# A change to a kernel

A Trainium2 kernel in raw Bass. Each change is traced through the code before it is run; then its result is given, and at the end why.

## The inputs

From the reference program:

~~~python
kernel_name = 'mk_gnn_preln_d4_gnn_r8_c6f7a5'
~~~

The reference program's inputs, by name, type and shape:

~~~text
x: float32 [6250, 96]
src: int32 [200000]
dst: int32 [200000]
edge_attr_32: float32 [200000, 32]
L0_gnn_W_in: float32 [96, 96]
L0_gnn_b_in: float32 [96]
L0_gnn_gcn_W: float32 [3, 96, 96]
L0_gnn_gcn_b: float32 [3, 96]
L0_gnn_W_out: float32 [96, 96]
L0_gnn_b_out: float32 [96]
L1_gnn_W1: float32 [96, 96]
L1_gnn_b1: float32 [96]
L1_gnn_a1: float32 [1]
L1_gnn_W2: float32 [96, 96]
L1_gnn_b2: float32 [96]
L2_gnn_mW1: float32 [128, 96]
L2_gnn_mb1: float32 [96]
L2_gnn_mW2: float32 [96, 96]
L2_gnn_mb2: float32 [96]
L2_gnn_gW1: float32 [128, 96]
L2_gnn_gb1: float32 [96]
L2_gnn_gW2: float32 [96, 1]
L2_gnn_gb2: float32 [1]
L2_gnn_uW1: float32 [192, 96]
L2_gnn_ub1: float32 [96]
L2_gnn_uW2: float32 [96, 96]
L2_gnn_ub2: float32 [96]
L2_gnn_ln_g: float32 [96]
L2_gnn_ln_b: float32 [96]
L3_gnn_qW: float32 [96, 96]
L3_gnn_kW: float32 [96, 96]
L3_gnn_vW: float32 [96, 96]
~~~

## The kernel

This version passes the check below. Parts that the changes do not touch are left out, as marked.

~~~python
from contextlib import ExitStack
import numpy as np
import concourse.bass as bass
from concourse import mybir
F32 = mybir.dt.float32
BF16 = mybir.dt.bfloat16
I32 = mybir.dt.int32
ALU = mybir.AluOpType
ACT = mybir.ActivationFunctionType
AX_X = mybir.AxisListType.X
N = 6250
EDGES = 200000
D = 96
# ... lines 14 to 16 left out
P = 128
TILES = -(-N // P)
NPAD = TILES * P
FULL = N // P
REST = N - FULL * P
GRP = 4
GROUPS = -(-TILES // GRP)
CH = P
U = 14
ITER = -(-EDGES // (CH * 2 * U))
STEPS = ITER * 2 * U
E = CH * STEPS
# ... lines 29 to 36 left out
MW = D + 1
# ... lines 38 to 45 left out
WIN = 3 * P
SETS = 7
GRPS = TILES * P // GD
QG = GRPS // SETS
PER = P // GD
ROW = 392
# ... lines 52 to 57 left out
GW = 3 * D
BIASES = ["L0_gnn_b_in", "L0_gnn_b_out", "L1_gnn_b1", "L1_gnn_b2", "L2_gnn_mb1", "L2_gnn_gb1", "L2_gnn_mb2",
          "L2_gnn_ub1", "L2_gnn_ub2", "L2_gnn_ln_g", "L2_gnn_ln_b"]
WEIGHTS = ["W_in_T", "gcn_T0", "gcn_T1", "gcn_T2", "W_out_T", "L1_gnn_W1", "L1_gnn_W2", "mW1_x", "gW1_x",
           "L2_gnn_mW2", "uW1_x", "uW1_a", "L2_gnn_uW2", "L3_gnn_qW", "L3_gnn_kW", "L3_gnn_vW"]
C_ID, C_TRI, C_IOTA = 0, P, 2 * P
C_BEFORE = C_IOTA + GRP * P
C_TRASH = C_BEFORE + P
C_GRP = C_TRASH + 1
C_BOUND = C_GRP + GROUPS
# ... lines 68 to 74 stand in the diff
SLOTS = 4
MT = 7
# ... lines 77 to 90 left out
def build(nc, x, src, dst, row_heads, src_rows, dst_rows, edge_t, consts, weights, bias, gcn_b, scalars, gate_w, mg_edge, qk_w, out):
    def dram(name, shape, dt=F32):
        return nc.dram_tensor(name, shape, dt, kind="Internal").ap()
    table = dram("table", (NPAD, D))
# ... lines 95 to 105 left out
    def by_tile(ap):
        return ap.rearrange("(t p) f -> p t f", p=P)
    with ExitStack() as ctx:
# ... lines 109 to 112 left out
        def sem(name):
            return ctx.enter_context(nc.semaphore(name))
        X = sb("X", [P, TILES, D])
        H = sb("H", [P, TILES, D])
        T = sb("T", [P, TILES, D])
        VA = sb("VA", [P, TILES * (D + AW)])
        V = VA[:, 0:TILES * D].rearrange("p (t f) -> p t f", t=TILES)
        AGG = VA[:, TILES * D:].rearrange("p (t f) -> p t f", t=TILES)
        KV = VA[:, 0:TILES * 2 * D].rearrange("p (t f) -> p t f", t=TILES)
        GA = sb("GA", [P, 2 * ROOM * (GW + 2 * D)])
        G = GA[:, 0:2 * U * GW].rearrange("p (h u f) -> p h u f", h=2, u=U)
# ... lines 124 to 133 left out
        flags = sb("flags", [CH, 4])
        flag = sb("flag", [P, 1], I32)
        small = sb("small", [CH, 4, U * HEADS])
        C = sb("C", [P, C_W])
        W = sb("W", [D, len(WEIGHTS), D])
        B = sb("B", [P, len(BIASES) + 3, D])
# ... lines 140 to 142 left out
        hT = sb("hT", [D, 2, GRP * P])
        deg = sb("deg", [P, TILES])
# ... lines 145 to 147 left out
        st = sb("st", [P, 5, TILES])
# ... lines 149 to 155 left out
        g_flat = G[:, :, :, :].rearrange("p h u f -> p (h u f)")
        a_flat = GA[:, 2 * U * GW:]
        lo_bits = [a_flat[0:CH, h * U * P // 2:(h + 1) * U * P // 2].bitcast(BF16).rearrange("p (u f) -> p u f", u=U)
                   for h in (0, 1)]
        hi_bits = [g_flat[0:CH, h * 1024:h * 1024 + U * 64 // 2].bitcast(BF16).rearrange("p (u f) -> p u f", u=U)
                   for h in (0, 1)]
# ... lines 162 to 168 stand in the diff
        t_flat = T[:, :, :].rearrange("p t f -> p (t f)")
# ... lines 170 to 175 left out
        found = sets(va, E // ROW, ROW).bitcast(I32)
        win_at = E // ROW + SETS * ROW
        win_d = sets(va, win_at, WIN).bitcast(I32)
# ... lines 179 to 201 left out
        row_f = s_flat[0:QG, SETS:2 * SETS]
        base_f = s_flat[0:QG, 2 * SETS:3 * SETS]
        row_i = s_flat[0:QG, 3 * SETS:4 * SETS].bitcast(I32)
        base_i = s_flat[0:QG, 4 * SETS:5 * SETS].bitcast(I32)
# ... lines 206 to 232 left out
        after = SLOTS * HEADS * SB
# ... lines 234 to 237 left out
        p_tr = [ps(f"p_tr{k}", [P, 512]) for k in (0, 1)]
        p_mm = [ps(f"p_mm{k}", [P, 512]) for k in (0, 1)]
        p_c = [*p_tr, *p_mm]
        p_four = ps("p_e", [P, 4, 512])
        p_e = [p_four[:, k, :] for k in range(4)]
# ... lines 243 to 250 left out
        inputs_landed = sem("inputs_landed")
        keys_cleared = sem("keys_cleared")
        keys_landed = sem("keys_landed")
        flags_ready = sem("flags_ready")
        flags_summed = sem("flags_summed")
# ... lines 256 to 265 stand in the diff
        nodes_landed = sem("nodes_landed")
# ... lines 267 to 277 left out
        bd_cleared = sem("bd_cleared")
# ... lines 279 to 283 left out
        onehot_ready = sem("onehot_ready")
# ... lines 285 to 292 stand in the diff
        product = sem("product")
        product_used = sem("product_used")
# ... lines 295 to 346 left out
        def wait(eng, s, v):
            if not isinstance(v, int) or v > 0:
                eng.wait_ge(s, v)
        def first(i):
# ... lines 351 to 365 left out
        def both_ways(eng, way):
            eng.wait_ge(flag_ready, 1)
# ... lines 368 to 380 left out
        def across(b):
            return min(SB, NPAD - b * SB)
        def tiles_of(b):
            return range(GRP * b, min(GRP * b + GRP, TILES))
        def width(n):
            return D if n < CONVS else MW if n == GATE else AW
        def wait_scattered(eng, n, i, h):
            if not first(i):
                for a in range(ACCS):
                    eng.wait_ge(scattered[n][a], i * (32 * acc_steps(a)) + 16 * acc_steps(a) * (h - 1))
# ... lines 391 to 397 stand in the diff
        def _(sp):
            def load(to, of):
                sp.dma_start(to, of).then_inc(inputs_landed, 16)
            sp.dma_start(heads_i, row_heads.unsqueeze(0).to_broadcast((QG, E // ROW))).then_inc(consts_landed, 16)
            sp.dma_start(C[:, :], consts).then_inc(consts_landed, 16)
            sp.dma_start(real_d, dst_c).then_inc(keys_landed, 16)
# ... lines 404 to 419 stand in the diff
                                 g_flat[:, 0:AROWS // P * AW]).then_inc(zeros_landed, 16)
            def put_tables(k, *tables):
                for g in range(GROUPS):
                    sp.wait_ge(table_ready, (k - 1) * GROUPS + g + 1)
                    group = slice(GRP * g, min(GRP * g + GRP, TILES))
                    for to, of in tables:
                        sp.dma_start(by_tile(to)[:, group, :], of[:, group, :]).then_inc(table_stored, 16)
# ... lines 427 to 451 left out
            def place_nodes():
                by_set = "(s q k) -> q s k"
                sp.wait_ge(nodes_counted, 1)
                sp.dma_start(node_deg.rearrange(by_set, s=SETS, k=GD), deg_n).then_inc(nodes_stored, 16)
                sp.dma_start(node_ends.rearrange(by_set, s=SETS, k=GD), ends_n).then_inc(nodes_stored, 16)
# ... lines 457 to 533 left out
            def attention():
# ... lines 535 to 540 left out
                sp.dma_start(out[FULL * P:N, :], X[0:REST, FULL, :]).then_inc(out_stored, 16)
                sp.wait_ge(out_stored, 16 * GROUPS)
            def way(fast):
# ... lines 544 to 568 left out
                for k, piece in enumerate(pieces):
                    sp.wait_ge(out_ready, k + 1)
                    full = slice(piece.start, min(piece.stop, FULL))
                    sp.dma_start(by_tile(out[0:FULL * P, :])[:, full, :], X[:, full, :]).then_inc(out_stored, 16)
                sp.dma_start(out[FULL * P:N, :], X[0:REST, FULL, :]).then_inc(out_stored, 16)
                sp.wait_ge(out_stored, 16 * (PIECES + 1))
            both_ways(sp, way)
        @block.gpsimd
        def _(pool):
# ... lines 578 to 589 stand in the diff
                pool.wait_ge(sources_landed, 16)
                pool.wait_ge(table_stored, 16 * GROUPS * 2)
                for k in range(2 * ITER):
                    wait(pool, hidden_ready, BANKS * (k - 1))
# ... lines 594 to 635 left out
            def attention():
                pool.wait_ge(gelu_wanted, 1)
                pool.memset(Vt, 0.0).then_inc(values_cleared, 1)
                pool.tensor_copy(ident_b, C[:, C_ID:C_ID + P]).then_inc(values_cleared, 1)
# ... lines 640 to 647 left out
            def way(fast):
                if fast:
# ... lines 650 to 655 stand in the diff
                    scatter_pass(GATE, CONVS + 2)
                    scatter_pass(ATTEND, CONVS + 4)
            both_ways(pool, way)
        @block.tensor
        def _(pe):
# ... lines 661 to 670 stand in the diff
                    pe.wait_ge(onehot_ready, i * 2 + (1 + h))
                    for j in range(U):
# ... lines 673 to 679 left out
                    count(i, 1)
                count(ITER - 1, 0)
                count(ITER - 1, 1, last=True)
                pe.wait_ge(deg_ready, 1)
                pe.matmul(p_mm[0][:, 0:TILES], C[:, C_TRI:C_TRI + P], deg[:, :], start=True, stop=True)
                pe.matmul(p_mm[1][:, 0:TILES], C[:, C_TRI + P - 1:C_TRI + P].to_broadcast((P, P)), deg[:, :],
                          start=True, stop=True).then_inc(cum_ready, 1)
            def turn_lists():
                pe.wait_ge(lists_ready, 1)
                for k in range(2 * SETS):
                    wait(pe, lists_kept, k - 3)
# ... lines 691 to 694 left out
                pe.wait_ge(lists_kept, 2 * SETS)
            def count_pairs():
# ... lines 697 to 703 left out
                def count(d, b):
                    for g in range(PER):
# ... lines 706 to 711 left out
                        wait(pe, counts_moved, d * PER + (g + 1 - DEPTH))
                        for c in range(3):
                            r = (g * 3 + c) % (3 * DEPTH)
                            mm = pe.matmul(p_e[g % DEPTH][:, 0:KEYS], hot_lo[r], hot_key[r], start=c == 0, stop=c == 2)
                        mm.then_inc(counts_ready, 1)
# ... lines 717 to 727 stand in the diff
                    for t in range(GRP * g, min(GRP * g + GRP, TILES)):
                        o = (t - GRP * g) * P
                        mm = pe.transpose(p_tr[k % 2][0:D, o:o + P], h_in[:, t, 0:D], ident)
                    mm.then_inc(turned, 1)
                turn(0)
                for g in range(GROUPS):
                    if g + 1 < GROUPS:
                        turn(g + 1)
                    k = at["turn"] + g
                    pe.wait_ge(hT_ready, k + 1)
                    for tiles_in in bank_tiles(g, len(ws)):
                        wait(pe, product_used, at["mm"] - 1)
                        for j, t in enumerate(tiles_in):
                            o = t - GRP * g
                            mm = pe.matmul(p_mm[at["mm"] % 2][:, j * cols:(j + 1) * cols],
                                           hT[:, k % 2, o * P:(o + 1) * P], w_all, start=True, stop=True)
                        mm.then_inc(product, 1)
                        at["mm"] += 1
                at["turn"] += GROUPS
            def close():
                for g in range(GROUPS):
                    pe.wait_ge(open_ready, g + 1)
                    wait(pe, product_used, at["mm"] - 1)
# ... lines 751 to 754 left out
                    mm.then_inc(product, 1)
# ... lines 756 to 818 left out
            def dense_heads(h_in):
# ... lines 820 to 823 left out
                def turn(g):
                    k = at["turn"] + g
                    wait(pe, hT_ready, k - 1)
                    for t in tiles_of(g):
                        o = (t - GRP * g) * P
                        mm = pe.transpose(p_tr[k % 2][0:D, o:o + P], h_in[:, t, 0:D], ident)
                    mm.then_inc(turned, 1)
# ... lines 831 to 850 left out
            def attention():
# ... lines 852 to 862 left out
                def scores(n):
                    b, d = n // TILES, n % TILES
                    for e in (3, 0, 1, 2):
                        rows = slice(e * HW, (e + 1) * HW)
                        if e == 3:
                            wait(pe, exps_ready, 3 * (n - 1))
                            if b and d == LAG + 1:
                                pe.wait_ge(heads_used, b)
                        elif e != 1:
                            wait(pe, exps_ready, 3 * (n - 1) + 1 + e // 2)
                        to = p_e[e] if e < 3 else p_last[n % 2]
# ... lines 874 to 877 left out
                def values(n):
                    b, d = n // TILES, n % TILES
                    if d == 0:
                        wait(pe, heads_ready, b)
# ... lines 882 to 897 left out
                pe.wait_ge(product_used, at["mm"])
                pe.wait_ge(values_cleared, 3)
                steps = GROUPS * TILES
                for n in range(steps + LAG):
# ... lines 902 to 907 left out
                    if n < steps:
# ... lines 909 to 915 stand in the diff
                    elif n:
# ... lines 917 to 919 left out
                if fast:
# ... lines 921 to 929 stand in the diff
                convolution(3)
                dense(H, ["L1_gnn_W2"])
# ... lines 932 to 944 left out
                else:
                    dense(H, ["L3_gnn_qW", "L3_gnn_kW", "L3_gnn_vW"])
                    scatter_pass(ATTEND)
# ... lines 948 to 955 stand in the diff
                    act.wait_ge(lists_turned, k + 1)
                    act.activation(to.rearrange("p (q c) -> p c q", c=3),
                                   p_e[k % 4][:, 0:3 * QG].rearrange("p (c q) -> p c q", c=3), ACT.Copy
                                   ).then_inc(lists_kept, 1)
            def move_counts():
                def move(d, b):
                    to = blk[b].rearrange("p (s n) -> p s n", n=P)
# ... lines 963 to 967 left out
                    for g in range(PER):
                        act.wait_ge(counts_ready, d * PER + (g + 1))
                        act.activation(to[:, :, g * GD:(g + 1) * GD],
# ... lines 971 to 980 stand in the diff
                    group = slice(GRP * g, min(GRP * g + GRP, TILES))
                    act.activation(parts[:, group, 0, :], T[:, group, :], ACT.Copy).then_inc(cast_ready, 1)
                for g in range(GROUPS):
                    k = at["turn"]
                    act.wait_ge(turned, k + 1)
                    if g >= 2:
                        act.wait_ge(product, at["mm"] + products(g - 1, n_w))
                    cols = min(GRP, TILES - GRP * g) * P
                    act.activation(hT[:, k % 2, 0:cols], p_tr[k % 2][0:D, 0:cols], ACT.Copy).then_inc(hT_ready, 1)
                    at["turn"] += 1
                    if cast and g >= 2:
                        first_part(g - 2)
                if cast:
                    first_part(GROUPS - 2)
                    first_part(GROUPS - 1)
                at["mm"] += products(GROUPS, n_w)
            def gate(i, h, to):
                act.wait_ge(logit_ready, i * 2 + (1 + h))
                act.activation(to, small[:, 0, 0:U], ACT.Sigmoid, bias=sc[0:CH, 1:2]).then_inc(gate_ready, 1)
            def sum_pass():
                def body(i):
                    for h in (0, 1):
                        wait(act, sums_ready[h], i)
# ... lines 1004 to 1031 left out
            def dense_heads():
                for g in range(GROUPS):
                    k = at["turn"]
                    act.wait_ge(turned, k + 1)
                    if g >= 2:
                        act.wait_ge(product, at["mm"] + g - 1)
                    act.activation(hT[:, k % 2, 0:across(g)], p_tr[k % 2][0:D, 0:across(g)], ACT.Copy
                                   ).then_inc(hT_ready, 1)
# ... lines 1040 to 1044 left out
            def attention():
                for b in range(GROUPS):
                    for n in range(TILES * b, TILES * (b + 1)):
                        e = slot[n % SLOTS][:, :, 0:across(b)]
                        act.wait_ge(scores_ready, 2 * n + 1)
                        wait(act, summed, n - SLOTS + 1)
                        act.activation(e[:, 0:2, :], p_pair[:, :, 0:across(b)], ACT.Exp).then_inc(exps_ready, 1)
                        act.wait_ge(scores_ready, 2 * n + 2)
                        act.activation(e[:, 2, :], p_e[2][:, 0:across(b)], ACT.Exp).then_inc(exps_ready, 1)
                        act.activation(e[:, 3, :], p_last[n % 2][:, 0:across(b)], ACT.Exp).then_inc(exps_ready, 1)
# ... lines 1055 to 1057 left out
            def move_heads(b):
                act.wait_ge(summed, TILES * (b + 1))
                if b >= 2:
                    act.wait_ge(heads_turned, b - 1)
# ... lines 1062 to 1068 stand in the diff
                    elif n == 0:
                        move_counts()
# ... lines 1071 to 1078 stand in the diff
                dense()
                root()
                dense(cast=fast)
# ... lines 1082 to 1095 left out
                act.activation(T[:, :, :], T[:, :, :], ACT.Gelu).then_inc(gelu_nodes, 1)
# ... lines 1097 to 1107 left out
        def _(dve):
# ... lines 1109 to 1113 left out
            def bias_index(name):
                return BIASES.index(name) if name in BIASES else len(BIASES) + int(name)
            def per_feature(name):
# ... lines 1117 to 1124 stand in the diff
            dve.drain()
            dve.tensor_reduce(rank, below, AX_X, ALU.add)
# ... lines 1127 to 1133 stand in the diff
                              key_d[:, LAGS + 1:wide], ALU.is_equal)
            dve.drain()
            dve.tensor_reduce(flags[:, 0:1], t_flat[0:CH, 0:wide - 1], AX_X, ALU.max)
# ... lines 1137 to 1143 stand in the diff
            dve.tensor_reduce(rank, below_row, AX_X, ALU.add)
            dve.drain()
            dve.scalar_tensor_tensor(out=base_f, in0=row_f, scalar=float(ROW), in1=rank, op0=ALU.mult, op1=ALU.add)
# ... lines 1147 to 1153 stand in the diff
                              ALU.is_equal)
            dve.tensor_copy(lastg[:, 0:1], real_d[:, STEPS - 1:STEPS])
            dve.drain()
            dve.tensor_scalar(lastg[:, 1:GROUPS], C[0:CH, C_GRP + 1:C_GRP + GROUPS], lastg[:, 0:1], -1.0,
                              ALU.subtract, ALU.mult)
# ... lines 1159 to 1165 stand in the diff
            dve.tensor_scalar(place, place, float(GD), 1.0, ALU.min, ALU.add)
            dve.drain()
# ... lines 1168 to 1176 left out
            dve.tensor_scalar(ends_n, place_ends, -1.0, 0.0, ALU.add, ALU.max).then_inc(nodes_counted, 1)
            dve.tensor_reduce(flags[0:QG, 3:4], deg_n.rearrange("p s k -> p (s k)"), AX_X, ALU.add)
            dve.drain()
            dve.tensor_tensor(flags[0:QG, 2:3], flags[0:QG, 2:3], flags[0:QG, 3:4], ALU.subtract).then_inc(flags_ready, 1)
            dve.wait_ge(flags_summed, 1)
            dve.tensor_scalar(flag[:, :], p_mm[0][:, 0:1], float(E), None, ALU.add).then_inc(flag_ready, 1)
            dve.wait_ge(inputs_landed, 16 * n_inputs)
            def prepare_lists():
                dve.wait_ge(sources_found, 16 * SETS)
                dve.tensor_single_scalar(lo_i, win_s, P - 1, ALU.bitwise_and)
                dve.tensor_single_scalar(hi_i, win_s, 7, ALU.arith_shift_right)
# ... lines 1188 to 1193 left out
            def mark_pairs(bias_name, finish):
# ... lines 1195 to 1197 left out
                def mark(d, b):
# ... lines 1199 to 1203 left out
                    for g in range(PER):
                        if g % 2 == 0:
                            wait(dve, counts_ready, d * PER + (g + 2 - DEPTH))
# ... lines 1207 to 1218 left out
                dve.wait_ge(lists_kept, 2 * SETS)
# ... lines 1220 to 1239 stand in the diff
                dve.drain()
                rsqrt(1.0)
                dve.tensor_copy(dinv[:, :], st[:, 2, :])
            def degrees():
                dve.wait_ge(zeros_landed, 16 * ACCS)
                dve.wait_ge(sources_found, 16 * SETS)
                dve.tensor_single_scalar(dst_hi.bitcast(I32), real_d, 7, ALU.arith_shift_right)
                dve.tensor_single_scalar(dst_lo.bitcast(I32), real_d, P - 1, ALU.bitwise_and)
# ... lines 1248 to 1265 left out
                dve.tensor_copy(deg[:, :], p_e[0][:, 0:TILES]).then_inc(deg_ready, 1)
                dve.drain()
                invert_degrees()
                dve.wait_ge(cum_ready, 1)
                dve.tensor_copy(st[:, 4, :], p_mm[1][:, 0:TILES])
                dve.memset(st[:, 0, :], 1.0)
                dve.drain()
                dve.tensor_tensor_scan(st[:, 3, :], st[:, 0, :], st[:, 4, :], 0.0, ALU.mult, ALU.add)
                dve.drain()
                dve.tensor_tensor(st[:, 3, :], st[:, 3, :], st[:, 4, :], ALU.subtract)
                dve.drain()
                dve.tensor_tensor(st[:, 3, :], st[:, 3, :], p_mm[0][:, 0:TILES], ALU.add)
                dve.drain()
                dve.tensor_scalar(ends[:, :], st[:, 3, :], -1.0, 0.0, ALU.add, ALU.max)
                dve.drain()
            def moments(to, of, tmp, one):
                def pair(ap):
                    return ap.unsqueeze(2).to_broadcast([P, ap.shape[1], D])
# ... lines 1284 to 1295 left out
            def norm(to, of, tmp, relu=False, centred=False):
                if not centred:
                    moments(to, of, tmp, slice(0, TILES))
                rsqrt(1e-5)
                if relu:
                    dve.scalar_tensor_tensor(out=to[:, :, :], in0=to[:, :, :], scalar=0.0, in1=per_node(st[:, 2, :]),
                                             op0=ALU.max, op1=ALU.mult).then_inc(nodes_ready, 1)
                else:
                    dve.tensor_tensor(to[:, :, :], to[:, :, :], per_node(st[:, 2, :]), ALU.mult)
                dve.drain()
# ... lines 1306 to 1314 left out
            def dense(tos, ready=False, biases=None, factor=None, base=None, table=False,
                      split=None):
                if ready:
                    dve.sem_inc(nodes_ready, 1)
                for g in range(GROUPS):
                    for tiles_in in bank_tiles(g, len(tos)):
                        dve.wait_ge(product, at["mm"] + 1)
                        n_t = len(tiles_in)
                        group = slice(tiles_in.start, tiles_in.stop)
                        held = p_mm[at["mm"] % 2][:, 0:n_t * len(tos) * D].rearrange(
                            "p (t k f) -> p t k f", t=n_t, k=len(tos))
                        for k, to in enumerate(tos):
                            rows = held[:, :, k, :]
                            to = to[:, group, 0:D]
                            if biases:
                                bias_row = B[:, bias_index(biases[k]), :].unsqueeze(1).to_broadcast([P, n_t, D])
                                op = dve.tensor_tensor(to, rows, bias_row, ALU.add)
                            elif factor is not None:
                                op = dve.tensor_tensor(to, rows, factor[:, group].unsqueeze(2).to_broadcast(
                                    [P, n_t, D]), ALU.mult)
                            elif base is not None:
                                op = dve.tensor_tensor(to, rows, base[:, group, :], ALU.add)
                            else:
                                op = dve.tensor_copy(to, rows)
                        op.then_inc(product_used, 1)
                        at["mm"] += 1
                    if table:
                        dve.drain()
                        dve.sem_inc(table_ready, 1)
                    if split is not None and g:
                        split_group(g - 1, split)
                if split is not None:
                    split_group(GROUPS - 1, split)
                dve.drain()
# ... lines 1349 to 1392 left out
            def sum_pass():
# ... lines 1394 to 1417 left out
                for g in range(GROUPS):
                    if g + 1 < GROUPS:
                        open_nodes(g + 1)
                    n_t = min(GRP, TILES - GRP * g)
                    to = AGG[:, GRP * g:GRP * g + n_t, 0:MW]
# ... lines 1423 to 1427 left out
                    dve.tensor_tensor(to, to, p_mm[at["mm"] % 2][:, 0:n_t * MW].rearrange("p (t f) -> p t f", t=n_t),
                                      ALU.add).then_inc(product_used, 1)
# ... lines 1430 to 1476 left out
            def scatter_pass(n):
# ... lines 1478 to 1503 left out
                if n < ATTEND:
                    dve.memset(g_flat, 0.0).then_inc(zeros_wanted, 1)
            def dense_heads():
                dve.wait_ge(values_cleared, 3)
                for g in range(GROUPS):
                    n_t = len(tiles_of(g))
# ... lines 1510 to 1512 left out
                    dve.wait_ge(product, at["mm"] + 1)
                    dve.tensor_copy(Vt[:, GRP * g:GRP * g + n_t, :, 0:DH],
                                    p_mm[at["mm"] % 2][:, 0:n_t * D].rearrange("p (t e f) -> p t e f", t=n_t, e=HEADS)
                                    ).then_inc(product_used, 1)
                    at["mm"] += 1
            def finish_heads(b):
                n_t = len(tiles_of(b))
# ... lines 1520 to 1531 left out
                dve.tensor_tensor(of, of, done_t[:, 0:n_t, :], ALU.add).then_inc(out_ready, 1)
            def attention():
                for b in range(GROUPS):
                    for n in range(TILES * b, TILES * (b + 1)):
                        dve.wait_ge(mask_ready, n + 1)
                        for pair in (0, 1):
                            e = slot[n % SLOTS][:, 2 * pair:2 * pair + 2, 0:across(b)]
                            dve.wait_ge(clipped, 2 * n + pair + 1)
                            dve.tensor_tensor(e, e, p_mm[n % 2][:, 0:across(b)].unsqueeze(1).to_broadcast(
                                [P, 2, across(b)]), ALU.mult).then_inc(weighed, 1)
                        if b and n % TILES == LAG - 1:
# ... lines 1543 to 1549 stand in the diff
                        if n:
                            adjacency(n, bias_name, finish)
# ... lines 1552 to 1561 left out
                    finish(slice(0, TILES), T)
                def add_to_x(of):
                    dve.tensor_tensor(X[:, :, :], X[:, :, :], of, ALU.add)
# ... lines 1565 to 1578 stand in the diff
                def relu_step(of, tmp):
                    dve.scalar_tensor_tensor(out=H[:, of, :], in0=AGG[:, of, 0:D], scalar=0.0, in1=H[:, of, :],
                                             op0=ALU.max, op1=ALU.add)
                for n in range(3):
                    convolution(n, str(n), relu_step)
                    dve.drain()
                    dve.sem_inc(nodes_ready, 1)
# ... lines 1586 to 1594 left out
                dve.sem_inc(nodes_ready, 1)
# ... lines 1596 to 1615 left out
                dve.sem_inc(nodes_ready, 1)
# ... lines 1617 to 1640 left out
def kernel(**inputs):
# ... lines 1642 to 1651 left out
    src, dst = (np.concatenate([a[k], pads]) for k in ("src", "dst"))
# ... lines 1653 to 1678 left out
~~~

## The check

Each version is built for the chip and then run in the instruction-level simulator with its race detector on. The run must end, and the outputs must be finite and agree with the reference within bounds. A version can fail by a data race, a semaphore race, a deadlock, NaN or inf, wrong values, a read of memory that it has not written, or a refusal by the build. The simulator fills memory that was never written with NaN and refuses most reads of bytes that still belong to an earlier tile.

## Change 1, to the kernel above

~~~diff
--- before.py
+++ after.py
@@ -68,7 +68,7 @@
 C_W = C_BOUND + SETS
 CONVS = 5
 GATE, ATTEND = CONVS, CONVS + 1
-FAST_STAGES = 13
+FAST_STAGES = 12
 HW = 32
 SB = GRP * P
 LAG = 3
@@ -162,7 +162,8 @@
         h_flat = H[:, :, :].rearrange("p t f -> p (t f)")
         v_flat = V[:, :, :].rearrange("p t f -> p (t f)")
         wide = STEPS + 2 * LAGS
-        key_d = h_flat[0:CH, 0:wide].bitcast(I32)
+        key_d = a_flat[0:CH, SETS * WIN:SETS * WIN + wide].bitcast(I32)
+        normed = g_flat[:, 0:TILES * D].rearrange("p (t f) -> p t f", t=TILES)
         real_d = key_d[:, LAGS:LAGS + STEPS]
         r_flat = R[:, :, :, :].rearrange("p h u f -> p (h u f)")
         va = VA[:, :]
@@ -256,10 +257,9 @@
         flag_ready = sem("flag_ready")
         cleared = sem("cleared")
         consts_landed = sem("consts_landed")
-        rows_wanted = sem("rows_wanted")
-        rows_found = sem("rows_found")
-        windows_wanted = sem("windows_wanted")
-        windows_found = sem("windows_found")
+        nodes_in = sem("nodes_in")
+        finds_wanted = sem("finds_wanted")
+        dst_found = sem("dst_found")
         sources_found = sem("sources_found")
         nodes_counted = sem("nodes_counted")
         nodes_stored = sem("nodes_stored")
@@ -285,8 +285,8 @@
         onehot_used = sem("onehot_used")
         deg_ready = sem("deg_ready")
         cum_ready = sem("cum_ready")
-        root_wanted = sem("root_wanted")
-        root_ready = sem("root_ready")
+        stats_wanted = sem("stats_wanted")
+        stats_ready = sem("stats_ready")
         nodes_ready = sem("nodes_ready")
         turned = sem("turned")
         hT_ready = sem("hT_ready")
@@ -391,7 +391,8 @@
         pieces = [slice(TILES * k // PIECES, TILES * (k + 1) // PIECES) for k in range(PIECES)]
         at_batch = lambda i, h: bass.ds(i * (2 * U) + U * h, U)
         src_c, dst_c = (v.rearrange("(p s) -> p s", p=CH) for v in (src, dst))
-        n_inputs = 11
+        n_inputs = 9
+        stats_first = 3
         def stores(d, b):
             return 16 * (d // 2) if isinstance(d, int) else d * 8 + (-8 * b)
         @block.sync
@@ -404,16 +405,16 @@
             sp.wait_ge(keys_cleared, 2)
             sp.dma_start(key_d[1:CH, 0:LAGS], dst_c[0:CH - 1, STEPS - LAGS:STEPS]).then_inc(keys_landed, 16)
             sp.dma_start(key_d[0:CH - 1, LAGS + STEPS:wide], dst_c[1:CH, 0:LAGS]).then_inc(keys_landed, 16)
+            sp.wait_ge(bd_cleared, 2)
+            sp.dma_start(X[:, 0:FULL, :], by_tile(x[0:FULL * P, :])).then_inc(nodes_in, 16)
+            sp.dma_start(X[0:REST, FULL, :], x[FULL * P:N, :]).then_inc(nodes_in, 16)
             load(W[:, :, :], weights.rearrange("n i o -> i n o"))
             load(B[:, 0:len(BIASES), :], bias.unsqueeze(0).to_broadcast((P, len(BIASES), D)))
             load(B[:, len(BIASES):, :], gcn_b.unsqueeze(0).to_broadcast((P, 3, D)))
             load(gw2[:, :], gate_w.unsqueeze(0).to_broadcast((P, D)))
             load(sc[:, :], scalars.unsqueeze(0).to_broadcast((P, 2)))
-            sp.wait_ge(bd_cleared, 2)
             for a in range(EG):
                 load(BD[a * ED:(a + 1) * ED, a, :, :], mg_edge)
-            load(X[:, 0:FULL, :], by_tile(x[0:FULL * P, :]))
-            load(X[0:REST, FULL, :], x[FULL * P:N, :])
             def clear_sums():
                 for a in range(ACCS):
                     sp.dma_start(acc_d[a].rearrange("(p t) f -> p (t f)", p=P),
@@ -578,12 +579,12 @@
             def gather(to, of, at, s):
                 pool.indirect_dma_start(out=to, out_offset=None, in_=of,
                                         in_offset=bass.IndirectOffsetOnAxis(ap=at, axis=0)).then_inc(s, 16)
-            pool.wait_ge(rows_wanted, 1)
+            pool.wait_ge(finds_wanted, 1)
             for k in range(SETS):
-                gather(found[:, k, :], dst.rearrange("(r c) -> r c", c=ROW), row_i[:, k:k + 1], rows_found)
-            pool.wait_ge(windows_wanted, 1)
+                gather(found[:, k, :], dst.rearrange("(r c) -> r c", c=ROW), row_i[:, k:k + 1], dst_found)
+            pool.wait_ge(finds_wanted, 2)
             for k in range(SETS):
-                gather(win_d[:, k, :], dst.unsqueeze(1), base_i[:, k:k + 1], windows_found)
+                gather(win_d[:, k, :], dst.unsqueeze(1), base_i[:, k:k + 1], dst_found)
             for k in range(SETS):
                 gather(win_s[:, k, :], src.unsqueeze(1), base_i[:, k:k + 1], sources_found)
             def sum_pass():
@@ -650,6 +651,7 @@
                     sum_pass()
                     attention()
                 else:
+                    pool.wait_ge(hT_ready, GROUPS)
                     pool.memset(g_flat, 0.0).then_inc(cleared, 1)
                     for n in range(CONVS):
                         scatter_pass(n, n + 1)
@@ -661,10 +663,34 @@
             pe.wait_ge(inputs_landed, 16 * n_inputs)
             pe.wait_ge(consts_landed, 32)
             ident = C[:, C_ID:C_ID + P]
+            at = {}
+            def first_layer():
+                pe.wait_ge(nodes_ready, 1)
+                def turn(g):
+                    wait(pe, hT_ready, g - 1)
+                    for t in tiles_of(g):
+                        o = (t - GRP * g) * P
+                        mm = pe.transpose(p_tr[g % 2][0:D, o:o + P], normed[:, t, :], ident)
+                    mm.then_inc(turned, 1)
+                turn(0)
+                for g in range(GROUPS):
+                    if g + 1 < GROUPS:
+                        turn(g + 1)
+                    n_t = len(tiles_of(g))
+                    wait(pe, product_used, g - 1)
+                    to = p_mm[g % 2][:, 0:n_t * D]
+                    pe.matmul(to.rearrange("p (t f) -> p t f", t=n_t), C[0:1, C_TRI:C_TRI + P],
+                              B[0:1, BIASES.index("L0_gnn_b_in"), :].unsqueeze(1).to_broadcast([1, n_t, D]),
+                              start=True, stop=False)
+                    pe.wait_ge(hT_ready, g + 1)
+                    for o in range(n_t):
+                        mm = pe.matmul(to[:, o * D:(o + 1) * D], hT[:, g % 2, o * P:(o + 1) * P],
+                                       W[:, WEIGHTS.index("W_in_T"), :], start=False, stop=o == n_t - 1)
+                    mm.then_inc(product, 1)
+            first_layer()
             pe.wait_ge(flags_ready, 1)
             pe.matmul(p_mm[0][:, 0:1], C[0:CH, C_TRI + P - 1:C_TRI + P].to_broadcast((CH, P)), flags[:, 2:3],
                       start=True, stop=True).then_inc(flags_summed, 1)
-            at = {}
             def degrees():
                 counts = p_e[0][:, 0:TILES]
                 def count(i, h, first=False, last=False):
@@ -717,11 +743,14 @@
                 tiles(pe, count, 0)
                 pe.wait_ge(counts_moved, TILES * PER)
                 conv(TILES - 1, (TILES - 1) % 2, range(TILES))
-            def dense(h_in, ws):
+            def dense(h_in, ws, first=False):
                 w_0, cols = WEIGHTS.index(ws[0]), len(ws) * D
                 w_all = W[:, w_0:w_0 + len(ws), :].rearrange("p n f -> p (n f)")
-                at["stage"] += 1
-                pe.wait_ge(nodes_ready, at["stage"])
+                if first:
+                    pe.wait_ge(product_used, GROUPS)
+                else:
+                    at["stage"] += 1
+                    pe.wait_ge(nodes_ready, at["stage"])
                 def turn(g):
                     k = at["turn"] + g
                     wait(pe, hT_ready, k - 1)
@@ -909,7 +938,7 @@
                         mask(n)
                 turn_heads(GROUPS - 1, steps + LAG)
             def way(fast):
-                at.update(turn=0, mm=0, stage=0)
+                at.update(turn=GROUPS, mm=GROUPS, stage=1)
                 def convolution(n):
                     if not fast:
                         scatter_pass(n)
@@ -921,9 +950,8 @@
                     turn_lists()
                 else:
                     degrees()
-                dense(H, ["W_in_T"])
                 for n in range(3):
-                    dense(H, [f"gcn_T{n}"])
+                    dense(H, [f"gcn_T{n}"], first=n == 0)
                     convolution(n)
                 dense(H, ["W_out_T"])
                 dense(H, ["L1_gnn_W1"])
@@ -948,8 +976,42 @@
             both_ways(pe, way)
         @block.scalar
         def _(act):
-            act.wait_ge(inputs_landed, 16 * n_inputs)
             at = {}
+            def root():
+                at["root"] += 1
+                act.wait_ge(stats_wanted, at["root"])
+                act.activation(st[:, 1, :], st[:, 0, :], ACT.Sqrt).then_inc(stats_ready, 1)
+            def norm_nodes():
+                act.wait_ge(stats_wanted, 1)
+                for t in range(TILES):
+                    op = act.activation(normed[:, t, :], X[:, t, :], ACT.Square, bias=st[:, 3, t:t + 1],
+                                        accum_out=st[:, 0, t:t + 1])
+                op.then_inc(stats_ready, 1)
+                at.update(root=1)
+                root()
+                act.wait_ge(stats_wanted, 3)
+                for t in range(TILES):
+                    op = act.activation(normed[:, t, :], X[:, t, :], ACT.Relu, bias=st[:, 4, t:t + 1],
+                                        scale=st[:, 2, t:t + 1])
+                op.then_inc(nodes_ready, 1)
+            def first_layer():
+                def turn(g):
+                    act.wait_ge(turned, g + 1)
+                    if g >= 2:
+                        act.wait_ge(product, g - 1)
+                    act.activation(hT[:, g % 2, 0:across(g)], p_tr[g % 2][0:D, 0:across(g)], ACT.Copy
+                                   ).then_inc(hT_ready, 1)
+                turn(0)
+                for g in range(GROUPS):
+                    if g + 1 < GROUPS:
+                        turn(g + 1)
+                    n_t = len(tiles_of(g))
+                    act.wait_ge(product, g + 1)
+                    act.activation(H[:, GRP * g:GRP * g + n_t, :],
+                                   p_mm[g % 2][:, 0:n_t * D].rearrange("p (t f) -> p t f", t=n_t), ACT.Relu
+                                   ).then_inc(product_used, 1)
+            norm_nodes()
+            first_layer()
             def keep_lists():
                 for k in range(2 * SETS):
                     to = (lo_t, keys_t)[k % 2][:, k // 2 * 3 * QG:(k // 2 + 1) * 3 * QG]
@@ -971,10 +1033,6 @@
                                        p_e[g % DEPTH][:, 0:KEYS].rearrange("p (s n) -> p s n", n=GD), ACT.Copy
                                        ).then_inc(counts_moved, 1)
                 tiles(act, move, 0)
-            def root():
-                at["root"] += 1
-                act.wait_ge(root_wanted, at["root"])
-                act.activation(st[:, 1, :], st[:, 0, :], ACT.Sqrt).then_inc(root_ready, 1)
             def dense(n_w=1, cast=False):
                 def first_part(g):
                     act.wait_ge(product_used, at["mm"] + g + 1)
@@ -1062,7 +1120,7 @@
                 act.activation(accT[b % 2][:, 0:across(b)], p_sums[:, 0:across(b)], ACT.Copy
                                ).then_inc(heads_ready, 1)
             def way(fast):
-                at.update(turn=0, mm=0, root=0)
+                at.update(turn=GROUPS, mm=GROUPS, root=stats_first)
                 def convolution(n):
                     if not fast:
                         scatter_pass(n)
@@ -1071,8 +1129,6 @@
                 if fast:
                     keep_lists()
                 root()
-                root()
-                dense()
                 for n in range(3):
                     dense(cast=fast)
                     convolution(n)
@@ -1117,8 +1173,8 @@
                 return B[:, bias_index(name), :].unsqueeze(1).to_broadcast(nodes)
             dve.memset(key_d[:, 0:LAGS], -1).then_inc(keys_cleared, 1)
             dve.memset(key_d[:, LAGS + STEPS:wide], 1 << 30).then_inc(keys_cleared, 1)
+            dve.memset(X[:, FULL, :], 0.0).then_inc(bd_cleared, 1)
             dve.memset(BD[:, :, :, :], 0.0).then_inc(bd_cleared, 1)
-            dve.memset(X[:, FULL, :], 0.0).then_inc(bd_cleared, 1)
             dve.wait_ge(consts_landed, 32)
             for k in range(SETS):
                 dve.tensor_scalar(below[:, k, :], heads_i, bounds[:, k:k + 1], None, ALU.is_lt)
@@ -1127,7 +1183,7 @@
             dve.drain()
             dve.tensor_scalar(row_f, rank, -1.0, 0.0, ALU.add, ALU.max)
             dve.drain()
-            dve.tensor_copy(row_i, row_f).then_inc(rows_wanted, 1)
+            dve.tensor_copy(row_i, row_f).then_inc(finds_wanted, 1)
             dve.wait_ge(keys_landed, 16 * 3)
             dve.tensor_tensor(t_flat[0:CH, 0:wide - 1], key_d[:, 0:wide - 1], key_d[:, 1:wide], ALU.is_gt)
             dve.tensor_tensor(t_flat[0:CH, wide:2 * wide - LAGS - 1], key_d[:, 0:wide - LAGS - 1],
@@ -1137,7 +1193,11 @@
             dve.tensor_reduce(flags[:, 1:2], t_flat[0:CH, wide:2 * wide - LAGS - 1], AX_X, ALU.max)
             dve.drain()
             dve.tensor_tensor(flags[:, 2:3], flags[:, 0:1], flags[:, 1:2], ALU.add)
-            dve.wait_ge(rows_found, 16 * SETS)
+            dve.wait_ge(nodes_in, 32)
+            dve.tensor_reduce(st[:, 3, :], X[:, :, :], AX_X, ALU.add)
+            dve.drain()
+            dve.tensor_scalar(st[:, 3, :], st[:, 3, :], -1.0 / D, None, ALU.mult).then_inc(stats_wanted, 1)
+            dve.wait_ge(dst_found, 16 * SETS)
             for k in range(SETS):
                 dve.tensor_scalar(below_row[:, k, :], found[:, k, :], bounds[:, k:k + 1], None, ALU.is_lt)
             dve.drain()
@@ -1147,7 +1207,7 @@
             dve.drain()
             dve.tensor_scalar(base_f, base_f, float(E - WIN), None, ALU.min)
             dve.drain()
-            dve.tensor_copy(base_i, base_f).then_inc(windows_wanted, 1)
+            dve.tensor_copy(base_i, base_f).then_inc(finds_wanted, 1)
             dve.tensor_tensor(keep[:, 1:STEPS], real_d[:, 1:STEPS], real_d[:, 0:STEPS - 1], ALU.is_equal)
             dve.memset(keep[:, 0:1], 0.0)
             dve.tensor_tensor(open_c[:, :], key_d[:, LAGS + STEPS:LAGS + STEPS + 1], real_d[:, STEPS - 1:STEPS],
@@ -1159,7 +1219,27 @@
             dve.tensor_copy(iota_lo, C[:, C_IOTA:C_IOTA + P])
             dve.tensor_copy(iota_key.rearrange("p (s n) -> p s n", n=GD),
                             C[:, C_IOTA:C_IOTA + KSTEP * TILES].rearrange("p (s n) -> p s n", n=KSTEP)[:, :, 1:GD + 1])
-            dve.wait_ge(windows_found, 16 * SETS)
+            def rsqrt(plus):
+                at["root"] += 1
+                dve.tensor_scalar(st[:, 0, :], st[:, 0, :], plus, None, ALU.add).then_inc(stats_wanted, 1)
+                dve.wait_ge(stats_ready, at["root"])
+                dve.reciprocal(st[:, 2, :], st[:, 1, :])
+                dve.drain()
+                dve.tensor_tensor(st[:, 1, :], st[:, 2, :], st[:, 2, :], ALU.mult)
+                dve.drain()
+                dve.tensor_tensor(st[:, 1, :], st[:, 1, :], st[:, 0, :], ALU.mult)
+                dve.drain()
+                dve.tensor_scalar(st[:, 1, :], st[:, 1, :], -0.5, 1.5, ALU.mult, ALU.add)
+                dve.drain()
+                dve.tensor_tensor(st[:, 2, :], st[:, 2, :], st[:, 1, :], ALU.mult)
+                dve.drain()
+            dve.wait_ge(stats_ready, 1)
+            at.update(root=1)
+            dve.tensor_scalar(st[:, 0, :], st[:, 0, :], 1.0 / D, None, ALU.mult)
+            dve.drain()
+            rsqrt(1e-5)
+            dve.tensor_tensor(st[:, 4, :], st[:, 3, :], st[:, 2, :], ALU.mult).then_inc(stats_wanted, 1)
+            dve.wait_ge(dst_found, 32 * SETS)
             for k in range(SETS):
                 dve.tensor_scalar(place[:, k, :], win_d[:, k, :], bounds[:, k:k + 1], -1.0, ALU.subtract, ALU.max)
             dve.drain()
@@ -1220,20 +1300,6 @@
                 tiles(dve, mark, 0)
                 finished(TILES - 2, TILES % 2)
                 finished(TILES - 1, 1 - TILES % 2)
-            def rsqrt(plus):
-                at["root"] += 1
-                dve.tensor_scalar(st[:, 0, :], st[:, 0, :], plus, None, ALU.add).then_inc(root_wanted, 1)
-                dve.wait_ge(root_ready, at["root"])
-                dve.reciprocal(st[:, 2, :], st[:, 1, :])
-                dve.drain()
-                dve.tensor_tensor(st[:, 1, :], st[:, 2, :], st[:, 2, :], ALU.mult)
-                dve.drain()
-                dve.tensor_tensor(st[:, 1, :], st[:, 1, :], st[:, 0, :], ALU.mult)
-                dve.drain()
-                dve.tensor_scalar(st[:, 1, :], st[:, 1, :], -0.5, 1.5, ALU.mult, ALU.add)
-                dve.drain()
-                dve.tensor_tensor(st[:, 2, :], st[:, 2, :], st[:, 1, :], ALU.mult)
-                dve.drain()
             def invert_degrees():
                 dve.tensor_copy(st[:, 0, :], deg[:, :])
                 dve.tensor_scalar(has_in[:, :], deg[:, :], 0.0, None, ALU.is_gt)
@@ -1543,7 +1609,7 @@
                             finish_heads(b - 1)
                 finish_heads(GROUPS - 1)
             def way(fast):
-                at.update(mm=0, root=0, table=0)
+                at.update(mm=GROUPS, root=stats_first, table=0)
                 def convolution(n, bias_name, finish):
                     dense([T], factor=dinv, table=not fast, split=n if fast else None)
                     if fast:
@@ -1565,14 +1631,10 @@
                     dve.drain()
                 if fast:
                     prepare_lists()
-                    norm(H, X, T, relu=True)
                     dve.wait_ge(nodes_landed, 32)
                     invert_degrees()
                 else:
                     degrees()
-                    norm(H, X, T, relu=True)
-                dense([T], biases=["L0_gnn_b_in"])
-                dve.tensor_scalar(H[:, :, :], T[:, :, :], 0.0, None, ALU.max).then_inc(nodes_ready, 1)
                 if not fast:
                     add_feature(X[:, :, :], "L0_gnn_b_out")
                     dve.memset(R[:, :, :, :], 0.0)
~~~

### Trace

1. The hunks in order.
 - `FAST_STAGES` goes 13 to 12.
 - `key_d` moves from H to `a_flat` at `SETS * WIN`; `normed` is new, over `g_flat`.
 - Semaphores `rows_*`/`windows_*` become `nodes_in`, `finds_wanted`, `dst_found`; `root_*` become `stats_wanted`, `stats_ready`.
 - `n_inputs` goes 11 to 9; `stats_first = 3`.
 - SP loads X earlier, on `nodes_in`.
 - Pool uses the merged find semaphores, and waits on `hT_ready` before its slow-path memset.
 - PE gains `first_layer` ahead of the flags matmul, `dense(first=)` and new start counts.
 - ACT gains `norm_nodes` and `first_layer`, and starts `way` with `root=stats_first`.
 - DVE reorders memsets, computes means, moves `rsqrt` earlier, starts `way` with `mm=GROUPS, root=stats_first`, and drops the old norm and first dense.

2. Sizes. ITER = ceil(200000/3584) = 56, STEPS = 1568, TILES = 49, GROUPS = 13. `normed` takes 49*96 = 4704 of the 2*14*288 = 8064 columns of `g_flat`. `key_d` starts at 7*384 = 2688 of `a_flat`, above `lo_bits`, which end at 14*128 = 1792. Its end is 4256 + 2*LAGS. ROOM, LAGS and other users of `a_flat` are left out, so only `lo_bits` is cleared here.

3. Does the slow path overwrite `normed` too early? Pool's memset of `g_flat` waits `hT_ready` 13. ACT gives the 13th only after `turned` 13, so every transpose has read `normed`. `degrees` waits `zeros_landed` before the bit tables. That closes the slow path.

4. Inputs. `load` now runs for W, B (2), gw2, sc and the BD loop; the two X loads left, and 11 - 2 = 9 agrees. Both X DMAs wait `bd_cleared` 2, so the memset of the X tail is done. DVE waits `nodes_in` 32 and ACT follows it through `stats_wanted` 1. PE waits all inputs before using W and B. Nothing open.

5. Could second-round gathers satisfy `dst_found` 112? They are issued only after `finds_wanted` 2, which DVE increments after its own wait for 16*7 = 112. The next threshold is 32*7 = 224, the whole of both rounds. Closed.

6. PE `first_layer` at g = 0, 1, 6, 12. The wait on `product_used` is for g - 1: none at 0 and 1, 5 at g = 6, 11 at g = 12. Bank `p_mm[g % 2]` was last read by group g - 2, whose release is count g - 1. Correct inside the loop. The bias matmul has K = 1, starts at partition 0 for both operands, and writes n_t*96 columns (384 where n_t = 4) with `start=True`; the later ones accumulate into the same columns. On the Trainium skill's PSUM page the first matmul clears the bank's bits and later matmuls add where bits are set, which fits. The triangular matrix's row 0 must be ones; the flags matmul uses column `P - 1` as ones, consistent with an upper triangle including the diagonal.

7. What separates the last group from the flags matmul? Group 12 has n_t = 1 and sits in `p_mm[0][:, 0:96]`. ACT reads it after `product` 13 and then increments `product_used` to 13. PE, right after `first_layer()`, executes only `pe.wait_ge(flags_ready, 1)` and writes `p_mm[0][:, 0:1]`. `flags_ready` comes from DVE, and none of DVE's printed waits before it, the last of which are `stats_ready` 2 and `dst_found` 224, is after ACT's PSUM read. So column 0 of one bank can be written while ACT reads it. The order depends on whether DVE's node placement outlasts the first layer. This is a missing edge, open as a possible data race.

8. The stats handshake, counted from zero.
 - DVE, after the means: `stats_wanted` = 1.
 - ACT waits 1, runs 49 squares, and `op.then_inc(stats_ready, 1)` makes `stats_ready` = 1.
 - DVE waits 1, sets `root=1`, calls `rsqrt(1e-5)`: root = 2, `stats_wanted` = 2, wait for `stats_ready` 2.
 - ACT sets `root=1`, `root()` makes it 2, waits `stats_wanted` 2, and makes `stats_ready` = 2. DVE continues.
 - DVE writes `st[:, 4, :]`: `stats_wanted` = 3. ACT waits 3, and its last Relu increments `nodes_ready`, not `stats_ready`.
 The state entering `way` is `stats_wanted` = 3, `stats_ready` = 2. The two counts differ.

9. Do the start values in `way` respect that difference? ACT has `at.update(turn=GROUPS, mm=GROUPS, root=stats_first)`: root = 3. DVE has `at.update(mm=GROUPS, root=stats_first, table=0)`: also 3. On either path the first use is `invert_degrees`, which calls `rsqrt(1.0)`. DVE: root = 4, `stats_wanted` = 4, then `dve.wait_ge(stats_ready, at["root"])`, a wait for 4. ACT `root()`: root = 4, the wait for `stats_wanted` 4 passes, and the Sqrt makes `stats_ready` = 3. DVE needs 4.

10. Could anything else supply the missing increment? `stats_ready` is a new name, so every line naming it must stand in the diff: its declaration, the norm's one increment, the increment in `root`, and DVE waits. The next `root()` on ACT waits for `stats_wanted` 5, which only DVE's following `rsqrt` gives, and DVE is stopped before it. Left-out uses of `root()` cannot help, since each asks for 5 or more. Correcting any reading of step 8 as an early pass: the waits there are met exactly; only the carried offset is one too high for the ready side.

11. Remaining counts, briefly. PE `way` starts with stage = 1 after ACT's single `nodes_ready`, and `dense(first=True)` waits `product_used` 13 for H. Turn and mm start at 13 on PE and ACT, matching 13 increments each. These agree. DVE's mm = 13 also agrees with `product`.

12. Weighing. The PSUM edge of step 7 is met earlier but turns on timing or on how orders are judged. The wait of steps 8 to 10 can never be met on any schedule or path: three increments against a threshold of four. The forecast is that DVE stops in `invert_degrees`, with ACT and PE waiting behind it, and the run never ends; a data race at `p_mm[0]` is the second candidate.

Verdict before the run: it deadlocks (chance of passing: 3 in 100).

### Result

The version failed with a data race.

~~~text
PsumBankConflict: PSUM bank conflict (core 0): Activation READ(p_mm0) and the earlier PE WRITE(p_mm0) both use PSUM bank 2, partitions 0-31, and nothing orders them: the earlier instruction is PE instruction #112 and engine Activation is only synchronized with PE instructions through #111.
Prior Instruction I-13366 :  PE Matmult wait:S[flags_ready]>=1 out=[dt.float32@p_mm0_set:[[512, 128], [1, 1]]] in=[dt.float32@flags_set+2:[[4, 128], [1, 1]], dt.float32@C_set+255:[[917, 128], [0, 128]]] start_tensor_calc=True stop_tensor_calc=True tile_size=(128, 128) tile_position=(0, 0)  update:S[flags_summed]++1
Current Instruction I-31307 : ACT Activation wait:S[product]>=13 out=[dt.float32@H_set+4608:[[4704, 128], [1, 96]]] in=[dt.float32@p_mm0_set:[[512, 128], [1, 96]], 0, 1, 0] func=ActivationFunctionType.Relu  update:S[product_used]++1
~~~

## Trying a fix

Step 7 found this: I-13366, PE #112, writes `p_mm0` on `flags_ready` alone, while I-31307 reads it after `product` 13, which covers PE only through #111. PE must wait for `product_used` at `GROUPS`. Steps 8 to 10 also hold, so DVE's `root` must start one lower.

~~~diff
--- before.py
+++ after.py
@@ -689,4 +689,5 @@
                     mm.then_inc(product, 1)
             first_layer()
+            pe.wait_ge(product_used, GROUPS)
             pe.wait_ge(flags_ready, 1)
             pe.matmul(p_mm[0][:, 0:1], C[0:CH, C_TRI + P - 1:C_TRI + P].to_broadcast((CH, P)), flags[:, 2:3],
@@ -1610,5 +1611,5 @@
                 finish_heads(GROUPS - 1)
             def way(fast):
-                at.update(mm=GROUPS, root=stats_first, table=0)
+                at.update(mm=GROUPS, root=stats_first - 1, table=0)
                 def convolution(n, bias_name, finish):
                     dense([T], factor=dinv, table=not fast, split=n if fast else None)
~~~

ACT's thirteenth `product_used` follows its last read of the bank and needs nothing after the flags matmul, so the new wait orders them without a cycle. DVE then waits for `stats_ready` 3, which ACT's first `root()` in `way` supplies, while `stats_wanted` still reaches 4. The remaining risk is a hidden overlap of `key_d`, `normed` or H with left-out scratch views, which the printed lines cannot exclude. Chance of passing: 77 in 100.

The patched version failed with a data race.

~~~text
RaceCondition: Single-core race (core 0)
READ(dinv) without proper synchronization with prior op WRITE(dinv) which is DVE instruction #92, but this READ is only synchronized with DVE instructions through #91.
Prior Instruction I-37162 : DVE TensorCopy out=[dt.float32@dinv_set:[[49, 128], [1, 49]]] in=[dt.float32@st_set+98:[[245, 128], [1, 49]]] 
Current Instruction I-37164 : DVE TensorTensor wait:S[product]>=14 out=[dt.float32@T_set:[[4704, 128], [1, 384]]] in=[dt.float32@p_mm1_set:[[512, 128], [1, 384]], dt.float32@dinv_set:[[49, 128], [1, 4], [0, 96]]] op=AluOpType.mult  update:S[product_used]++1
  Fil
~~~

### A second try, on top of the first

The `p_mm0` conflict is gone, and `product` 14 was reached, so DVE has passed `invert_degrees`; a fault that the first one hid now shows. I-37162, DVE #92, is `dve.tensor_copy(dinv[:, :], st[:, 2, :])`. I-37164 reads `dinv` as `factor` in the first `dense([T], factor=dinv, ...)`, while DVE is known complete only through #91. Its wait for `product` 14 orders it after PE, not after DVE's own copy. Change 1 deleted the fast path's input dense; `norm` already stood before `invert_degrees()`, so that dense, with its closing `dve.drain()`, was what stood between copy and read. The slow path still has drains in `degrees`. The repair has to supply a drain after the copy; inside `invert_degrees` it serves both callers. The message is cut after `Fil`.

~~~diff
--- before.py
+++ after.py
@@ -1308,4 +1308,5 @@
                 rsqrt(1.0)
                 dve.tensor_copy(dinv[:, :], st[:, 2, :])
+                dve.drain()
             def degrees():
                 dve.wait_ge(zeros_landed, 16 * ACCS)
~~~

The drain completes the copy before any later DVE instruction on either path, and it changes no semaphore count, so it cannot add a deadlock. `has_in` is written before earlier drains in `rsqrt`. The carried `root`, `mm` and `nodes_ready` counts agree in the printed lines. What may still fail is another ordering that the deleted dense supplied, or an overlap of scratch views in left-out lines. Chance of passing: 79 in 100.

The patched version passed the check.

The pass bears out that the three edits together let the program finish in order; it was not run on a chip. This cures the faults. The first try's "DVE's `root` must start one lower" is too strong: an extra `stats_ready` increment on ACT would serve, and no run tested that edit alone. The second try's "has to supply a drain" is too strong as well: a semaphore that the copy increments and DVE waits for before the read would also order the two. PE's flags matmul gives up its overlap with ACT's last bank read. On the slow path the new drain is more than needed. The `dinv` message comes from the fast path, and no printed result shows a run of the slow path, so what is said of that path rests on the code.

## Why change 1 failed

The checker requires an order between two engines that use one PSUM bank and quadrant; the message supplies that rule. Before the change, the flags matmul was PE's first use of `p_mm[0]`, and PE's dense products came after `both_ways` had waited `flag_ready`.

The second race has its own rule. The Trainium skill's VectorE page says that program order on the engine does not make a read after a write safe.

A chip would be exposed to the bank fault too. The Trainium skill's PSUM page says that accesses by two engines to one bank and quadrant at the same time raise `PSUM_COLLISION`, and that colliding reads return wrong data. Without overlap, a flags matmul that lands before the Relu still overwrites column 0 of tile 48's product.

The trace in hindsight. Step 12 went wrong. It ranked the `stats_ready` wait above the bank because the race "turns on timing or on how orders are judged". The message judges by sync, "nothing orders them", so luck in timing was not needed. Both accesses stand before `both_ways` in their own engines' code, while the deadlock lies in `invert_degrees`, inside `way`. A stop of DVE there holds back neither access, so the race is met whether or not the run would later deadlock.

Steps 8 to 10 recount correctly. That fault is real by the code, though no run showed it, since the first try mended it together with the bank.

Step 7 stopped at one bank write. In `degrees`, PE also writes `p_mm[0]` and `p_mm[1]`, and the loop's wait for 11 leaves groups 11 and 12 unreleased; these writes likely lacked the same edge. The patched version's wait for `GROUPS` stands before `degrees` and covers them.

No step asked what the deleted fast-path dense had supplied besides its product. Its closing drain was the order that the `dinv` copy had leaned on.

To carry over. When a stage that cycles through PSUM banks is moved ahead of another user of those banks, check that this user is ordered after the last groups' releases, since the loop's own wait stops short of them. Where a missing order and a certain deadlock both exist, rank them by which the program reaches first. When a stage is deleted, check which drains and waits went with it.
